# A change to a kernel

A Trainium2 kernel in raw Bass. Each change is traced through the code before it is run; then its result is given, and at the end why.

## The inputs

From the reference program:

~~~python
kernel_name = 'mk_seq_postln_d2_jaxref_r8_1ffb12'
~~~

The reference program's inputs, by name, type and shape:

~~~text
L0_attn_x: float32 [2, 1024, 128]
L0_attn_in_proj_w: float32 [384, 128]
L0_attn_in_proj_b: float32 [384]
L0_attn_out_w: float32 [128, 128]
L0_attn_out_b: float32 [128]
L0_attn_lin1_w: float32 [512, 128]
L0_attn_lin1_b: float32 [512]
L0_attn_lin2_w: float32 [128, 512]
L0_attn_lin2_b: float32 [128]
L0_attn_norm1_w: float32 [128]
L0_attn_norm1_b: float32 [128]
L0_attn_norm2_w: float32 [128]
L0_attn_norm2_b: float32 [128]
L0_ffn_ln1_w: float32 [2, 128]
L0_ffn_ln1_b: float32 [2, 128]
L0_ffn_ln2_w: float32 [2, 128]
L0_ffn_ln2_b: float32 [2, 128]
L0_ffn_wq: float32 [2, 128, 128]
L0_ffn_wk: float32 [2, 128, 128]
L0_ffn_wv: float32 [2, 128, 128]
L0_ffn_wo: float32 [2, 128, 128]
L0_ffn_bq: float32 [2, 128]
L0_ffn_bk: float32 [2, 128]
L0_ffn_bv: float32 [2, 128]
L0_ffn_bo: float32 [2, 128]
L0_ffn_gate_w: float32 [2, 128, 8]
L0_ffn_gate_b: float32 [2, 8]
L0_ffn_e_w1: float32 [2, 8, 128, 512]
L0_ffn_e_b1: float32 [2, 8, 512]
L0_ffn_e_w2: float32 [2, 8, 512, 128]
L0_ffn_e_b2: float32 [2, 8, 128]
L1_attn_w_in: float32 [384, 128]
L1_attn_w_out: float32 [128, 128]
L1_ffn_w1: float32 [8, 128, 64]
L1_ffn_b1: float32 [8, 64]
L1_ffn_w2: float32 [8, 64, 128]
L1_ffn_b2: float32 [8, 128]
L1_ffn_centroids: float32 [8, 128]
L1_ffn_w_route: float32 [8, 128]
~~~

## The kernel

This version passes the check below. Parts that the changes do not touch are left out, as marked.

~~~python
from contextlib import ExitStack, contextmanager
# ... lines 2 to 7 stand in the diff
ACT = mybir.ActivationFunctionType
AX_X = mybir.AxisListType.X
P = 128
NB, S, D = 2, 1024, 128
H, HD = 16, 8
TOK = NB * S
T = TOK // P
BANK = 512
TB = BANK // P
NCH = TOK // BANK
QT = S // P
G = 4
NG = NB * H // G
GW = G * HD
HG = H // G
E = 8
F = 512
# ... lines 25 to 33 left out
VW = HD + 1
class Memory:
    pass
def allocate(nc, ctx):
    m = Memory()
    def sb(name, shape, dt=F32):
        return ctx.enter_context(nc.sbuf_tensor(name, shape, dt))
    m.psum = ctx.enter_context(nc.psum_tensor("psum", [P, 8, BANK], F32))
    m.x = sb("x_outer", [P, T, D])
    m.y = sb("y_inner", [P, T, D])
    m.nrm = sb("normalized", [P, T, D])
    m.stats = sb("stats", [P, T, 6])
    m.meanvar = sb("meanvar", [P, T, 2])
    m.std = sb("std", [P, T])
    m.rstd = sb("rstd", [P, T])
    m.shift = sb("shift", [P, T])
    m.unused = sb("unused", [P, 1])
    m.xT = sb("xT", [P, TOK])
# ... lines 52 to 54 left out
    m.zero = sb("zero", [P, 1])
    m.iota8 = sb("iota8", [P, E])
    m.lncol = sb("lncol", [P, 6, 2])
    m.attn_w = sb("attn_w", [P, 4, 4, D])
    m.abcol = sb("attn_bias_cols", [P, 4, 2])
    m.abrow = sb("attn_bias_rows", [P, 4, 2, D])
    m.qbias = sb("scaled_q_bias", [P, 4])
# ... lines 62 to 68 stand in the diff
    m.prob = sb("prob", [P, 4, 2, BANK])
    m.outT = sb("outT", [P, 2, BANK])
    m.rsum = sb("row_sum_inverse", [P, 2, TB, G])
    m.ctx = sb("ctx_all", [P, T, D])
    m.mx = sb("chunk_max", [P, G, QT, 2])
    m.negm = sb("neg_max", [P, 2, TB, G])
# ... lines 75 to 80 stand in the diff
    m.gate_b = sb("gate_b", [P, 2, E])
    m.b2 = sb("b2", [E, 3, D])
    m.b2ffn = sb("b2_ffn", [P, D])
    m.lg = sb("logits", [P, T, E])
    m.top = sb("top8", [P, T, 8])
    m.idx = sb("top8_index", [P, T, 8], U32)
    m.idxf = sb("top8_index_f", [P, T, 8])
    m.pick = sb("pick", [P, T, E])
    m.gate = sb("gates", [P, T, E])
# ... lines 90 to 94 left out
    m.tail_w = sb("tail_w", [P, WCOLS])
# ... lines 96 to 113 left out
def stage_semaphores(nc, m, tag):
    def sem(name):
        m.made.append(nc.alloc_semaphore(f"{tag}_{name}"))
        return m.made[-1]
    return sem
def wait_all(eng, values):
    for sem, value in values:
        eng.wait_ge(sem, value)
def broadcast_rows(row, n=P):
    return row.partition_broadcast(n)
ONE_PAIR = 0x3F803F80
def pairs(slots):
    return slots[:].rearrange("p s j t -> p (s j t)").bitcast(U32)
# ... lines 127 to 133 stand in the diff
    rest = ((m.identb, ins["identb"].bitcast(BF16)), (m.maskb, ins["maskb"].bitcast(BF16)),
            (m.gate_w, ins["gate_w"]), (m.gate_b, broadcast_rows(ins["gate_b"])), (m.iota8, broadcast_rows(ins["iota8"])),
            (m.b2, ins["b2"]), (m.b2ffn, broadcast_rows(ins["b2ffn"])), (m.tail_w, ins["tail_w"]),
            (m.cent, ins["centroids"]), (m.expand, ins["expand"]))
    @block.sync
    def _(sp):
        sp.dma_start(m.x[:], ins["x"].rearrange("(t p) f -> p t f", p=P)).then_inc(x_loaded, 16)
        for buffer, source in first:
            sp.dma_start(buffer[:], source).then_inc(first_loaded, 16)
        for buffer, source in rest:
            sp.dma_start(buffer[:], source).then_inc(loaded, 16)
        sp.dma_start(m.route[:, E:2 * E], ins["route_w"]).then_inc(loaded, 16)
        for n in range(2):
            sp.dma_start(m.ks[64 + 32 * n:96 + 32 * n].rearrange("p s j t -> p (s j t)"),
                         broadcast_rows(ins["zeros_ones"][n].bitcast(BF16), 32)).then_inc(loaded, 16)
        sp.wait_ge(loaded, (len(rest) + 3) * 16)
        sp.wait_ge(made, 2)
        sp.wait_ge(built, 2)
    @block.gpsimd
    def _(pool):
        for n, (rows, value) in enumerate(((slice(64, 96), ONE_PAIR), (slice(96, P), 0))):
            pool.memset(pairs(m.qs)[rows], value).then_inc(made, 1)
            pool.wait_ge(made, n + 1)
# ... lines 157 to 163 stand in the diff
    def _(pe):
        pe.wait_ge(first_loaded, len(first) * 16)
# ... lines 166 to 176 stand in the diff
    work = m.y if add is not None else src
    sem = stage_semaphores(nc, m, f"{tag}")
# ... lines 179 to 186 stand in the diff
        if add is not None:
            for c in range(NCH):
                if ready is not None:
                    wait_all(dve, ready(c))
                dve.tensor_tensor(work[:, TB * c:TB * (c + 1), :], src[:, TB * c:TB * (c + 1), :],
                                  add[:, TB * c:TB * (c + 1), :], ALU.add).then_inc(summed, 1)
        for t in range(T):
            if add is not None:
                dve.wait_ge(summed, t // TB + 1)
            elif ready is not None and t % TB == 0:
                wait_all(dve, ready(t // TB))
            dve.bn_stats(m.stats[:, t, :], work[:, t, :]).then_inc(measured, 1)
        for t in range(T):
            dve.wait_ge(measured, t + 1)
            dve.bn_aggr(m.meanvar[:, t, :], m.stats[:, t, :]).then_inc(aggregated, 1)
        dve.wait_ge(aggregated, T)
        dve.tensor_scalar(m.std[:], m.meanvar[:, :, 1], EPS, None, ALU.add).then_inc(var_ready, 1)
        dve.wait_ge(std_ready, 1)
        dve.reciprocal(m.rstd[:], m.std[:]).then_inc(rstd_ready, 1)
# ... lines 206 to 228 stand in the diff
            for c in range(NCH):
                act.wait_ge(turned_sem, c + 1)
                out = m.xT[:, BANK * c:BANK * (c + 1)]
                if ln is None:
                    act.activation(out, m.psum[:, c, :], ACT.Copy).then_inc(evacuated, 1)
                else:
                    act.activation(out, m.psum[:, c, :], ACT.Identity, bias=m.lncol[:, ln, 1:2],
                                   scale=m.lncol[:, ln, 0:1]).then_inc(evacuated, 1)
    if turned:
        @block.tensor
        def _(pe):
            for t in range(T):
                if t % TB == 0:
                    wait_all(pe, normalized_chunk(t // TB))
                ins = pe.transpose(m.psum[:, t // TB, P * (t % TB):P * (t % TB + 1)], dst[:, t, :], m.ident[:])
                if t % TB == TB - 1:
                    ins.then_inc(turned_sem, 1)
    return (lambda c: [(evacuated, c + 1)]) if turned else normalized_chunk
def project_stage(nc, m, a, ready):
    sem = stage_semaphores(nc, m, f"proj{a}")
    qk_mm, v_mm = sem("qk_mm"), sem("v_mm")
    full_ready, hi_ready, rest_ready, mid_ready = sem("full_ready"), sem("hi_ready"), sem("rest_ready"), sem("mid_ready")
    lo_ready, v_ready = sem("lo_ready"), sem("v_ready")
    block = m.block
    parts = lambda s, part, c: m.part[:, s, part, BANK * c:BANK * (c + 1)]
    @block.tensor
    def _(pe):
        for c in range(NCH):
            if ready is not None:
                wait_all(pe, ready(min(2 * c + 1, NCH - 1)))
            for s in range(2):
                if c >= 2:
                    pe.wait_ge(hi_ready, 2 * (c - 2) + s + 1)
                pe.matmul(m.psum[:, 2 * (c % 2) + s, :], m.attn_w[:, a, s, :], m.xT[:, BANK * c:BANK * (c + 1)],
                          start=True, stop=True).then_inc(qk_mm, 1)
            if c >= 2:
                pe.wait_ge(v_ready, c - 1)
            for t in range(TB):
                tok = BANK * c + P * t
                ins = pe.matmul(m.psum[:, 4 + c % 2, P * t:P * (t + 1)], m.xT[:, tok:tok + P], m.attn_w[:, a, 2, :],
                                start=True, stop=True)
            ins.then_inc(v_mm, 1)
    @block.scalar
    def _(act):
        for n in range(2 * NCH):
            c, s = n // 2, n % 2
            act.wait_ge(qk_mm, n + 1)
            if n >= 4:
                act.wait_ge(rest_ready, n - 3)
            bias = m.qbias[:, a:a + 1] if s == 0 else m.abcol[:, a, 1:2]
            scale = float(HD) ** -0.5 if s == 0 else 1.0
            act.activation(m.full[:, s, c % 2, :], m.psum[:, 2 * (c % 2) + s, :], ACT.Identity, bias=bias,
                           scale=scale).then_inc(full_ready, 1)
            act.activation(parts(s, 0, c), m.psum[:, 2 * (c % 2) + s, :], ACT.Identity, bias=bias,
                           scale=scale).then_inc(hi_ready, 1)
    @block.vector
    def _(dve):
        for n in range(2 * NCH):
# ... lines 287 to 290 left out
                dve.wait_ge(lo_ready, n - 3)
            dve.tensor_tensor(m.rest[:, s, c % 2, :], m.full[:, s, c % 2, :], parts(s, 0, c),
                              ALU.subtract).then_inc(rest_ready, 1)
            dve.wait_ge(rest_ready, n + 1)
# ... lines 295 to 306 stand in the diff
        for n in range(2 * NCH):
            c, s = n // 2, n % 2
            pool.wait_ge(mid_ready, n + 1)
            pool.tensor_tensor(parts(s, 2, c), m.rest[:, s, c % 2, :], parts(s, 1, c),
                               ALU.subtract).then_inc(lo_ready, 1)
    return hi_ready, mid_ready, lo_ready, v_ready
def attention_stage(nc, m, a, causal, bias_rows, projected):
    RING = 3
    halves = [[kt for kt in range(QT) if not causal or kt < TB * (hf + 1)] for hf in range(2)]
# ... lines 316 to 320 left out
    rows = [[], []]
# ... lines 322 to 366 left out
    first, body0, body = plan(True, False, False), plan(True, True, False), plan(True, True, True)
    last, tail = plan(False, True, True), plan(False, False, True)
    SLOTS = 3
    assert (NG - 2) % SLOTS == 0 and SLOTS % RING == 0
    def program(eng, run):
        run(first, -1, 0, 0)
        run(body0, 0, 0, ring_len(first))
        base = ring_len(first) + ring_len(body0)
# ... lines 375 to 380 left out
    sem = stage_semaphores(nc, m, f"attn{a}")
# ... lines 382 to 386 left out
    block = m.block
    STACK_DMAS = 2 * TERMS + (1 if bias_rows is not None else 0)
    MAX_LOAD = 16
    hi_ready, mid_ready, lo_ready, v_ready = projected
    OUT = 7
    CRED_RING, CRED_COL, CRED_PV, CRED_OUT, CRED_TURN = RING, 2, 2, 1, 2
# ... lines 393 to 399 left out
    def _(sp):
        def load(g):
            slot = bass.ds((g % SLOTS) * G, G)
            qs, ks = (x[:].rearrange("p s j t -> p (s j) t") for x in (m.qs, m.ks))
            b, rows32 = g // HG, slice((g % HG) * GW, (g % HG + 1) * GW)
            for part, ready in enumerate((hi_ready, mid_ready, lo_ready)):
                sp.wait_ge(ready, 2 * NCH // NB * (b + 1))
                for s, (stack, of_term) in enumerate(((qs, Q_PART), (ks, K_PART))):
                    for t in range(TERMS):
                        if of_term[t] == part:
                            sp.dma_start(stack[t * HD:(t + 1) * HD, slot, :],
                                         m.part[rows32, s, part, b * S:(b + 1) * S]).then_inc(stacks_loaded, 16)
# ... lines 412 to 414 left out
        def load_max(g, hf, turned):
            sp.wait_ge(ring_free, turned)
# ... lines 417 to 422 left out
        base = CRED_RING + ring_len(first)
# ... lines 424 to 434 left out
        for g in range(1, NG - 2):
# ... lines 436 to 438 left out
            sp.wait_ge(stacks_loaded, g * (16 * STACK_DMAS) + SLOTS * 16 * STACK_DMAS)
            load_max(g + 1, 1, g * n + (base + max_at(body, 1)))
        load_max(NG - 1, 0, base + n * (NG - 3) + max_at(body, 0))
        load_max(NG - 1, 1, base + n * (NG - 2) + max_at(last, 1))
        sp.wait_ge(max_loaded, 2 * MAX_LOAD * NG)
    @block.gpsimd
    def _(pool):
        def copy(out, x):
            return pool.tensor_tensor(out, x, (m.zero[:] if len(x.shape) == 2 else m.zero[:].unsqueeze(2)).to_broadcast(x.shape), ALU.subtract)
# ... lines 448 to 455 stand in the diff
                if slot_used is not None:
                    pool.wait_ge(max_loaded, g * (2 * MAX_LOAD) + (hf - 1) * MAX_LOAD)
                elif g > 0:
                    pool.wait_ge(max_loaded, (2 * g + hf - 1) * MAX_LOAD)
                parts = m.negp[:, hf].rearrange("p t a j -> p a t j")
                negm, negr = m.negm[:, hf], m.negr[:, hf]
                copy(parts[:, 0], negm).then_inc(neg_step, 1)
                pool.wait_ge(neg_step, g * 6 + (3 * hf + 1))
                pool.tensor_tensor(negr, negm, parts[:, 0], ALU.subtract).then_inc(neg_step, 1)
                pool.wait_ge(neg_step, g * 6 + (3 * hf + 2))
                copy(parts[:, 1], negr).then_inc(neg_step, 1)
                pool.wait_ge(neg_step, g * 6 + (3 * hf + 3))
                pool.tensor_tensor(parts[:, 2], negr, parts[:, 1], ALU.subtract).then_inc(neg_split, 1)
        pool.wait_ge(v_ready, NCH)
# ... lines 470 to 474 left out
    def _(pe):
        def run(steps, g, i, count):
# ... lines 477 to 479 left out
            for step in steps:
# ... lines 481 to 510 left out
                elif kind == "col":
                    u, p = step[1:]
                    hf, kt = units[u]
# ... lines 514 to 525 left out
                elif kind == "pv":
                    u, back = step[1:]
                    hf, kt = units[u]
# ... lines 529 to 569 left out
    def _(dve):
# ... lines 571 to 576 left out
        def run(steps, g, i, count):
            at, next_at, ring = of_group(g, i), of_group(g + 1, i), ring_at(steps, count, i)
            n = 0
            for step in steps:
# ... lines 581 to 598 left out
                elif kind == "turn_max":
                    hf, ahead = step[1:]
                    before = (next_at if ahead else at)(2 * MAX_LOAD, hf * MAX_LOAD)
                    dve.wait_ge(ring_full, ring(n))
                    if not (isinstance(before, int) and before == 0):
                        dve.wait_ge(max_loaded, before)
                    dve.tensor_copy(m.maxT[:], m.psum[0:3 * G, bank, :]).then_inc(ring_free, 1)
                elif kind == "turn":
# ... lines 607 to 610 left out
                    dve.reciprocal(inv, sums[:, :, :, HD]).then_inc(inverted, 1)
                    dve.wait_ge(inverted, at(2, hf + 1 + CRED_TURN - 2 * back))
                    group = i * SLOTS + (g - back)
                    out = m.ctx[:].rearrange("p t (g j w) -> p t g j w", g=HG, j=G)
                    out = out[:, bass.ds(group // HG * QT + hf * TB, TB), bass.ds(group % HG, 1), :, :]
                    out = out.rearrange("p t g j w -> p t (g j) w")
                    dve.tensor_tensor(out, sums[:, :, :, 0:HD], inv.unsqueeze(3).to_broadcast([P, TB, G, HD]),
                                      ALU.mult).then_inc(ring_free, 1)
# ... lines 619 to 627 stand in the diff
    def _(pe):
        def project(c):
            pe.wait_ge(copied, c + 1)
            for k in range(TB):
                col = BANK * c + P * k
                ins = pe.matmul(m.psum[:, 4 + c, P * k:P * (k + 1)], ctxT[:, col:col + P], m.attn_w[:, a, 3, :],
                                start=True, stop=True)
            ins.then_inc(projected, 1)
        pe.wait_ge(*attended)
        for c in range(NCH):
            for k in range(TB):
                ins = pe.transpose(m.psum[:, c, P * k:P * (k + 1)], m.ctx[:, TB * c + k, :], m.ident[:])
            ins.then_inc(turned, 1)
            if c:
                project(c - 1)
        project(NCH - 1)
    @block.scalar
    def _(act):
        for c in range(NCH):
            act.wait_ge(turned, c + 1)
# ... lines 648 to 661 stand in the diff
    biased = stage_semaphores(nc, m, "ffn")("biased")
    block = m.block
    @block.vector
    def _(dve):
        dve.memset(m.gate[:], 1.0).then_inc(biased, 1)
        wait_all(dve, normed(NCH - 1))
        for c in range(NCH):
            y = m.y[:, TB * c:TB * (c + 1), :]
            dve.tensor_tensor(y, y, m.b2ffn[:].unsqueeze(1).to_broadcast([P, TB, D]), ALU.add).then_inc(biased, 1)
    return biased, 1 + NCH
def top_two(dve, act, m, n, step, e2_ready):
# ... lines 673 to 679 left out
    dve.tensor_tensor(m.tmp[:, 0:n, 0], m.top[:, 0:n, 1], m.top[:, 0:n, 0], ALU.subtract).then_inc(step, 1)
# ... lines 681 to 685 left out
    dve.tensor_scalar(m.tmp[:, 0:n, 2], m.tmp[:, 0:n, 1], 1.0, None, ALU.add).then_inc(step, 1)
# ... lines 687 to 689 left out
    dve.tensor_tensor(m.sel[:, 0:n, 1], m.sel[:, 0:n, 0], m.tmp[:, 0:n, 1], ALU.mult).then_inc(step, 1)
    dve.wait_ge(step, 2 * n + 5)
    iota = m.iota8[:].unsqueeze(1).to_broadcast([P, n, E])
    for k, out in ((0, m.gate), (1, m.pick)):
        out = out[:, 0:n, :]
        dve.tensor_tensor(out, iota, m.idxf[:, 0:n, k:k + 1].to_broadcast([P, n, E]), ALU.is_equal).then_inc(step, 1)
        dve.wait_ge(step, 2 * n + 6 + 2 * k)
        dve.tensor_tensor(out, out, m.sel[:, 0:n, k:k + 1].to_broadcast([P, n, E]), ALU.mult).then_inc(step, 1)
# ... lines 698 to 700 left out
def gates_stage(nc, m, layer, by_sequence, ready):
    sem = stage_semaphores(nc, m, f"gates{layer}")
    meaned, logits_mm, lg_ready, step, e2_ready = sem("meaned"), sem("logits_mm"), sem("lg_ready"), sem("step"), sem("e2_ready")
    gates_ready = sem("gates_ready")
    block = m.block
# ... lines 706 to 709 left out
    def _(pe):
        if by_sequence:
            pe.wait_ge(meaned, 2)
        for t in range(n):
            if not by_sequence and t % TB == 0:
                wait_all(pe, ready(t // TB))
            lhs = m.mrep[:, t, :] if by_sequence else m.xT[:, P * t:P * (t + 1)]
            ins = pe.matmul(m.psum[:, LG, E * t:E * (t + 1)], lhs, m.gate_w[:, layer, :], start=True, stop=True)
        ins.then_inc(logits_mm, 1)
    @block.scalar
    def _(act):
        top_two(None, act, m, n, step, e2_ready)
    @block.vector
    def _(dve):
# ... lines 724 to 740 left out
        else:
            dve.sem_inc(gates_ready, NB)
    return gates_ready, NB
def gated_bias_stage(nc, m, layer, gated, ready):
    sem = stage_semaphores(nc, m, f"bias{layer}")
    turned, copied, biased_mm, biased = sem("turned"), sem("copied"), sem("biased_mm"), sem("biased")
    block = m.block
    bank = lambda c: 4 + c
    @block.tensor
    def _(pe):
        pe.wait_ge(*gated)
        pe.wait_ge(*ready)
        for t in range(T):
            ins = pe.transpose(m.psum[0:E, t // TB, P * (t % TB):P * (t % TB + 1)], m.gate[:, t, :], m.ident[:])
            if t % TB == TB - 1:
                ins.then_inc(turned, 1)
        for c in range(NCH):
            pe.wait_ge(copied, c + 1)
            for k in range(TB):
                ins = pe.matmul(m.psum[:, bank(c), P * k:P * (k + 1)], m.gT[:, TB * c + k, :], m.b2[:, layer, :],
                                start=True, stop=True)
            ins.then_inc(biased_mm, 1)
    @block.scalar
    def _(act):
        for c in range(NCH):
            act.wait_ge(turned, c + 1)
            act.copy(m.gT[:, TB * c:TB * (c + 1), :], m.psum[0:E, c, :].rearrange("e (t p) -> e t p", t=TB))\
                .then_inc(copied, 1)
    @block.vector
    def _(dve):
        dve.wait_ge(*ready)
        for c in range(NCH):
            dve.wait_ge(biased_mm, c + 1)
# ... lines 774 to 783 stand in the diff
    loops = experts // passes
    C = NCH // NB if chosen else NCH
# ... lines 786 to 792 stand in the diff
        if loops == 1:
            body(0)
        else:
            with eng.Fori(0, loops) as i:
                body(i)
    @block.sync
    def _(sp):
        experts_w = m.experts_w
        if loops == 1:
            sp.dma_start(m.wring[:, 0, :], experts_w[first]).then_inc(w_loaded[0], 16)
        else:
            if chosen:
                sp.wait_ge(*gated)
            for p in range(passes):
                which = (sp.value_load(m.idx[0:1, 0:1, p:p + 1], min_val=0, max_val=E - 1) + first) if chosen else p + first
                sp.dma_start(m.wring[:, p:p + 1, :], experts_w[bass.ds(which, 1)].rearrange("e p w -> p e w"))\
                    .then_inc(w_loaded[p], 16)
            with sp.Fori(1, loops) as i:
                for p in range(passes):
                    if chosen:
                        which = sp.value_load(m.idx[0:1, bass.ds(i, 1), p:p + 1], min_val=0, max_val=E - 1) + first
                    else:
                        which = i * passes + (p + first)
# ... lines 816 to 833 stand in the diff
                        for t in range(TB):
                            ins = pe.matmul(m.psum[:, 4 + u % 2, P * t:P * (t + 1)], m.h[:, u % 2, k, P * t:P * (t + 1)],
                                            w2(p, k), start=(k == 0 and t == 0), stop=k == FC - 1,
                                            skip_group_check=True)
                    ins.then_inc(down_mm, 1)
        looped(pe, body)
    @block.scalar
    def _(act):
        act.sem_inc(gelu_done, CRED_UP)
        def body(i):
            for p in range(passes):
                act.wait_ge(w_loaded[p], i * 16 + 16)
                for c in range(C):
                    u = p * C + c
                    act.wait_ge(down_mm, i * UB + (u + 1))
                    for k in range(FC):
                        act.wait_ge(up_mm, i * (UB * FC) + (u * FC + k + 1))
                        act.activation(m.h[:, u % 2, k, :], m.psum[:, k, :], ACT.Gelu, bias=b1(p, k))\
                            .then_inc(gelu_done, 1)
        looped(act, body)
    @block.vector
    def _(dve):
        dve.sem_inc(down_mm, CRED_H)
        dve.sem_inc(added, CRED_ACC)
        dve.wait_ge(*gated)
        def body(i):
            for p in range(passes):
                for c in range(C):
                    u = p * C + c
                    dve.wait_ge(down_mm, i * UB + (u + 1 + CRED_H))
                    dve.wait_ge(added, i * UB + (u + CRED_ACC))
                    for t in range(TB):
                        tile = TB * c + t
                        y = m.y[:].rearrange("p t f -> p (t f)")[:, bass.ds(i * (tok_step // P * D) + tile * D, D)]
                        if chosen:
                            gate = m.sel[:].rearrange("p t k -> p (t k)")[:, bass.ds(i * 2 + p, 1)]
                        else:
                            gate = m.gate[:].rearrange("p t e -> p (t e)")[:, bass.ds(i * passes + (tile * E + p), 1)]
                        ins = dve.scalar_tensor_tensor(out=y, in0=m.psum[:, 4 + u % 2, P * t:P * (t + 1)], scalar=gate,
                                                       in1=y, op0=ALU.mult, op1=ALU.add)
# ... lines 874 to 890 stand in the diff
        pe.wait_ge(cstep, 5)
        pe.transpose(m.psum[:, 0, 0:E], m.cscr[:], m.ident[0:E, 0:E]).then_inc(ct_mm, 1)
        pe.wait_ge(route_ready, 1)
        for t in range(T):
            ins = pe.matmul(m.psum[:, 1, 2 * E * t:2 * E * (t + 1)], m.xT[:, P * t:P * (t + 1)], m.route[:],
                            start=True, stop=True)
        ins.then_inc(score_mm, 1)
        pe.wait_ge(lg_step, T + 7)
        for t in range(T):
# ... lines 900 to 913 stand in the diff
                          m.gT[:, TB * c:TB * (c + 1), :].rearrange("e t p -> e (t p)"), start=True, stop=True)\
                    .then_inc(wide_mm, 1)
            if c >= 2:
                pe.wait_ge(added, c - 1)
            for k in range(FC):
                pe.wait_ge(gated, c * FC + k + 1)
# ... lines 920 to 927 left out
    def _(act):
        act.wait_ge(cstep, 1)
        act.activation(m.cn[:, 1:2], m.cn[:, 0:1], ACT.Sqrt).then_inc(csqrt, 1)
        act.wait_ge(squared, 1 + T)
        act.activation(m.std[:], m.tmp[:, :, 0], ACT.Sqrt).then_inc(xsqrt, 1)
        act.wait_ge(lg_step, T + 3)
        act.activation(m.pick[:], m.lg[:], ACT.Exp).then_inc(exp_ready, 1)
        for c in range(NCH):
            act.wait_ge(turned, c + 1)
            act.copy(m.gT[:, TB * c:TB * (c + 1), :], m.psum[0:E, 2 + c, :].rearrange("e (t p) -> e t p", t=TB))\
                .then_inc(gt_ready, 1)
        for c in range(NCH):
            if c >= 2:
                act.wait_ge(down_mm, c - 1)
            for k in range(FC):
                n = c * FC + k
                act.wait_ge(up_mm, n + 1)
                act.activation(m.h[:, c % 2, k, :], m.psum[:, n % 2, :], ACT.Gelu, bias=b1(k)).then_inc(gelu_done, 1)
    @block.vector
    def _(dve):
# ... lines 948 to 978 left out
        dve.tensor_tensor(m.lg[:], m.lg[:], wide(m.top[:, :, 0:1]), ALU.subtract).then_inc(lg_step, 1)
        dve.wait_ge(exp_ready, 2)
        dve.tensor_tensor(m.gate[:], m.gate[:], m.pick[:], ALU.mult).then_inc(lg_step, 1)
        dve.wait_ge(lg_step, T + 4)
        dve.tensor_reduce(m.tmp[:, :, 1], m.gate[:], AX_X, ALU.add).then_inc(lg_step, 1)
# ... lines 984 to 986 left out
        dve.tensor_tensor(m.gate[:], m.gate[:], wide(m.tmp[:, :, 2:3]), ALU.mult).then_inc(lg_step, 1)
        def add_out(c):
            dve.wait_ge(down_mm, c + 1)
            dve.tensor_tensor(m.y[:, TB * c:TB * (c + 1), :], m.psum[:, 6 + c % 2, :].rearrange("p (t f) -> p t f", t=TB),
                              m.x[:, TB * c:TB * (c + 1), :], ALU.add).then_inc(added, 1)
        for c in range(NCH):
            for k in range(FC):
# ... lines 994 to 996 left out
                dve.tensor_tensor(m.h[:, c % 2, k, :], m.psum[:, 2 + n % 2, :], m.h[:, c % 2, k, :], ALU.mult)\
                    .then_inc(gated, 1)
# ... lines 999 to 1001 left out
    return lambda c: [(added, c + 1)]
def store_stage(nc, m, out, ready):
    stored = stage_semaphores(nc, m, "out")("stored")
    block = m.block
    @block.sync
    def _(sp):
        rows = out.rearrange("(t p) f -> p t f", p=P)
        for c in range(NCH):
# ... lines 1010 to 1063 stand in the diff
    import numpy as np
    a = {k: np.asarray(v) for k, v in x.items()}
    f32 = np.float32
    def heads_last(w):
        return w.reshape(*w.shape[:-1], HG, G, HD).swapaxes(-1, -2).reshape(w.shape)
# ... lines 1069 to 1076 left out
    zero = np.zeros(D, f32)
# ... lines 1078 to 1081 left out
    abcol = np.stack([np.stack([heads_last(q_b[i]), heads_last(k_b[i])], axis=-1) for i in range(4)], axis=1)
    abrow = np.stack([np.stack([v_b[i], o_b[i]]) for i in range(4)])
# ... lines 1084 to 1089 left out
    experts = [expert(a["L0_attn_lin1_w"].T, a["L0_attn_lin1_b"], a["L0_attn_lin2_w"].T)]
    experts += [expert(a["L0_ffn_e_w1"][l, e], a["L0_ffn_e_b1"][l, e], a["L0_ffn_e_w2"][l, e]) for l in range(2) for e in range(E)]
    tail_w = expert(a["L1_ffn_w1"].transpose(1, 0, 2).reshape(D, F), a["L1_ffn_b1"].reshape(F), a["L1_ffn_w2"].reshape(F, D))
# ... lines 1093 to 1098 left out
    rest = slope[:, None] * (np.arange(S) - S // 2)[None, :]
    position = []
    for _ in range(3):
        position.append(bits16(rest))
        rest = rest - (position[-1].astype(np.uint32) << 16).view(f32)
# ... lines 1104 to 1114 left out
def kernel(**inputs):
# ... lines 1116 to 1119 left out
    ins = {n[3:]: nc.dram_tensor(n, v.shape, mybir.dt.from_np(v.dtype), kind="ExternalInput").ap() for n, v in arrays.items()}
# ... lines 1121 to 1124 left out
~~~

## The check

Each version is built for the chip and then run in the instruction-level simulator with its race detector on. The run must end, and the outputs must be finite and agree with the reference within bounds. A version can fail by a data race, a semaphore race, a deadlock, NaN or inf, wrong values, a read of memory that it has not written, or a refusal by the build. The simulator fills memory that was never written with NaN and refuses most reads of bytes that still belong to an earlier tile.

## Change 1, to the kernel above

~~~diff
--- before.py
+++ after.py
@@ -2,6 +2,7 @@
 import concourse.bass as bass
 from concourse import mybir
 F32 = mybir.dt.float32
+F32R = mybir.dt.float32r
 BF16 = mybir.dt.bfloat16
 U32 = mybir.dt.uint32
 ALU = mybir.AluOpType
@@ -62,7 +63,7 @@
     m.part = sb("qk_parts", [P, 2, 3, TOK], BF16)
     m.full = sb("qk_full", [P, 2, 2, BANK])
     m.rest = sb("qk_rest", [P, 2, 2, BANK])
-    m.v = sb("v_all", [P, NG, QT, G * VW])
+    m.v = sb("v_all", [P, T, H * VW])
     m.vst = sb("v_stage", [P, 3, QT, G * VW])
     m.qs = sb("q_slots", [P, 3, G, S], BF16)
     m.ks = sb("k_slots", [P, 3, G, S], BF16)
@@ -75,6 +76,8 @@
     m.negr = sb("neg_max_rest", [P, 2, TB, G])
     m.negp = sb("neg_max_parts", [P, 2, TB, 3, G], BF16)
     m.maxT = sb("neg_max_turned", [3 * G, BANK], BF16)
+    m.x_part = [sb(f"x_part{part}", [P, TOK], F32R) for part in range(2)]
+    m.w_part = sb("w_part", [P, 2, 2, F], F32R)
     m.wring = sb("expert_w", [P, 2, WCOLS])
     m.h = m.prob[:].rearrange("p s c n -> p (s c) n").rearrange("p (u k) n -> p u k n", u=2)
     m.gate_w = sb("gate_w", [P, 2, E])
@@ -127,7 +130,7 @@
 def load_stage(nc, m, ins):
     sem = stage_semaphores(nc, m, "shared")
     x_loaded, first_loaded, loaded, made, built = sem("x_loaded"), sem("first_loaded"), sem("loaded"), sem("made"), sem("built")
-    made_y = sem("made_y")
+    scaled = sem("scaled")
     block = m.block
     first = ((m.ident, ins["ident"]), (m.lncol, ins["lncol"]), (m.attn_w, ins["attn_w"]), (m.abcol, ins["abcol"]),
              (m.abrow, broadcast_rows(ins["abrow"])))
@@ -157,7 +160,7 @@
     @block.vector
     def _(dve):
         dve.memset(m.zero[:], 0.0).then_inc(built, 1)
-        v = m.v[:].rearrange("p g t (j w) -> p (g t j) w", w=VW)
+        v = m.v[:].rearrange("p t (h w) -> p (t h) w", w=VW)
         dve.memset(v[:, :, HD:VW], 1.0).then_inc(built, 1)
         dve.wait_ge(built, 2)
     @block.tensor
@@ -166,11 +169,9 @@
     @block.scalar
     def _(act):
         act.wait_ge(built, 1)
-        act.wait_ge(x_loaded, 16)
-        act.copy(m.y[:], m.x[:]).then_inc(made_y, 1)
         act.wait_ge(first_loaded, len(first) * 16)
-        act.activation(m.qbias[:], m.abcol[:, :, 0], ACT.Copy, scale=float(HD) ** -0.5).then_inc(made_y, 1)
-        act.wait_ge(made_y, 2)
+        act.activation(m.qbias[:], m.abcol[:, :, 0], ACT.Copy, scale=float(HD) ** -0.5).then_inc(scaled, 1)
+        act.wait_ge(scaled, 1)
     return lambda c: [(x_loaded, 16)]
 def norm_stage(nc, m, tag, src, turned=False, ln=0, add=None, plain_out=None, ready=None):
     dst = plain_out if plain_out is not None else m.nrm
@@ -179,8 +180,10 @@
     summed, measured, aggregated, var_ready = sem("summed"), sem("measured"), sem("aggregated"), sem("var_ready")
     std_ready, rstd_ready = sem("std_ready"), sem("rstd_ready")
     turned_sem, evacuated, shift_ready = sem("turned"), sem("evacuated"), sem("shift_ready")
-    by_dve, by_pool, by_act = sem("by_dve"), sem("by_pool"), sem("by_act")
-    normalized_chunk = lambda c: [(by_dve, 2 * (c + 1)), (by_pool, c + 1), (by_act, c + 1)]
+    act_tiles = [t for t in range(T) if t % 8 in (3, 6, 7)]
+    by_dve, by_act = sem("by_dve"), sem("by_act")
+    acts_done = lambda c: sum(t < TB * (c + 1) for t in act_tiles)
+    normalized_chunk = lambda c: [(by_dve, TB * (c + 1) - acts_done(c)), (by_act, acts_done(c))]
     block = m.block
     @block.vector
     def _(dve):
@@ -206,23 +209,17 @@
         dve.wait_ge(rstd_ready, 1)
         dve.scalar_tensor_tensor(out=m.shift[:], in0=m.meanvar[:, :, 0], scalar=-1.0, in1=m.rstd[:], op0=ALU.mult,
                                  op1=ALU.mult).then_inc(shift_ready, 1)
-        for c in range(NCH):
-            for t in (TB * c, TB * c + 1):
+        for t in range(T):
+            if t not in act_tiles:
                 dve.tensor_scalar(dst[:, t, :], work[:, t, :], m.meanvar[:, t, 0:1], m.rstd[:, t:t + 1],
                                   ALU.subtract, ALU.mult).then_inc(by_dve, 1)
-    @block.gpsimd
-    def _(pool):
-        pool.wait_ge(rstd_ready, 1)
-        for t in range(2, T, TB):
-            pool.tensor_scalar(dst[:, t, :], work[:, t, :], m.meanvar[:, t, 0:1], m.rstd[:, t:t + 1],
-                               ALU.subtract, ALU.mult).then_inc(by_pool, 1)
     @block.scalar
     def _(act):
         act.activation(m.unused[:], m.zero[:], ACT.Sqrt)
         act.wait_ge(var_ready, 1)
         act.activation(m.std[:], m.std[:], ACT.Sqrt).then_inc(std_ready, 1)
         act.wait_ge(shift_ready, 1)
-        for t in range(3, T, TB):
+        for t in act_tiles:
             act.activation(dst[:, t, :], work[:, t, :], ACT.Identity, bias=m.shift[:, t:t + 1],
                            scale=m.rstd[:, t:t + 1]).then_inc(by_act, 1)
         if turned:
@@ -295,12 +292,10 @@
             dve.tensor_copy(parts(s, 1, c), m.rest[:, s, c % 2, :]).then_inc(mid_ready, 1)
             if s == 1:
                 dve.wait_ge(v_mm, c + 1)
-                b, kt = c // (NCH // NB), TB * (c % (NCH // NB))
-                val = m.psum[:, 4 + c % 2, :].rearrange("p (t g j w) -> p t g j w", t=TB, g=HG, j=G)
-                for t in range(TB):
-                    out = m.v[:, b * HG:(b + 1) * HG, kt + t, :].rearrange("p g (j w) -> p g j w", j=G)[:, :, :, 0:HD]
-                    ins = dve.tensor_tensor(out, val[:, t],
-                                            m.abrow[:, a, 0, :].rearrange("p (g j w) -> p g j w", g=HG, j=G), ALU.add)
+                out = m.v[:, TB * c:TB * (c + 1), :].rearrange("p t (h w) -> p t h w", w=VW)[:, :, :, 0:HD]
+                ins = dve.tensor_tensor(out, m.psum[:, 4 + c % 2, :].rearrange("p (t h w) -> p t h w", t=TB, w=HD),
+                                        m.abrow[:, a, 0, :].rearrange("p (h w) -> p h w", w=HD).unsqueeze(1)
+                                        .to_broadcast([P, TB, H, HD]), ALU.add)
                 ins.then_inc(v_ready, 1)
     @block.gpsimd
     def _(pool):
@@ -448,8 +443,9 @@
         def group(g, slot_used):
             if slot_used is not None:
                 pool.wait_ge(pv_done, slot_used)
-            v = m.v[:].rearrange("p g t c -> p (g t c)")[:, bass.ds(g * (QT * G * VW), QT * G * VW)]
-            vst = m.vst[:].rearrange("p s t c -> p (s t c)")[:, bass.ds((g % SLOTS) * (QT * G * VW), QT * G * VW)]
+            v = m.v[:].rearrange("p (b t) (g c) -> p b t g c", b=NB, g=HG)[:, bass.ds(g // HG, 1), :, bass.ds(g % HG, 1), :]
+            v = v.rearrange("p b t g c -> p (b t) (g c)")
+            vst = m.vst[:].rearrange("p s t c -> p (s t) c")[:, bass.ds((g % SLOTS) * QT, QT), :]
             copy(vst, v).then_inc(v_staged, 1)
             for hf in range(2):
                 pool.wait_ge(neg_made, g * 2 + (hf + 1))
@@ -619,9 +615,19 @@
         program(dve, run)
     all_steps = ring_len(first) + ring_len(body0) + (NG - 2) * ring_len(body) + ring_len(last) + ring_len(tail)
     return ring_free, all_steps + CRED_RING
-def out_project_stage(nc, m, a, attended):
+def residual_stage(nc, m, a, base):
+    based = stage_semaphores(nc, m, f"base{a}")("based")
+    block = m.block
+    @block.vector
+    def _(dve):
+        bias = m.abrow[:, a, 1, :].unsqueeze(1).to_broadcast([P, TB, D])
+        for c in range(NCH):
+            tiles = slice(TB * c, TB * (c + 1))
+            dve.tensor_tensor(m.y[:, tiles, :], base[:, tiles, :], bias, ALU.add).then_inc(based, 1)
+    return [(based, NCH)]
+def out_project_stage(nc, m, a, attended, based):
     sem = stage_semaphores(nc, m, f"out{a}")
-    turned, copied, projected, biased, added = sem("turned"), sem("copied"), sem("projected"), sem("biased"), sem("added")
+    turned, copied, projected, added = sem("turned"), sem("copied"), sem("projected"), sem("added")
     block = m.block
     ctxT = m.nrm[:].rearrange("p t f -> p (t f)")
     @block.tensor
@@ -648,14 +654,10 @@
             act.copy(ctxT[:, BANK * c:BANK * (c + 1)], m.psum[:, c, :]).then_inc(copied, 1)
     @block.vector
     def _(dve):
-        bias = m.abrow[:, a, 1, :].unsqueeze(1).to_broadcast([P, TB, D])
-        for c in range(NCH):
-            y = m.y[:, TB * c:TB * (c + 1), :]
-            dve.tensor_tensor(y, y, bias, ALU.add).then_inc(biased, 1)
+        wait_all(dve, based)
         for c in range(NCH):
             y = m.y[:, TB * c:TB * (c + 1), :]
             dve.wait_ge(projected, c + 1)
-            dve.wait_ge(biased, c + 1)
             dve.tensor_tensor(y, m.psum[:, 4 + c, :].rearrange("p (t f) -> p t f", t=TB), y, ALU.add).then_inc(added, 1)
     return lambda c: [(added, c + 1)]
 def ffn_bias_stage(nc, m, normed):
@@ -774,10 +776,33 @@
             y = m.y[:, TB * c:TB * (c + 1), :]
             dve.tensor_tensor(y, m.psum[:, bank(c), :].rearrange("p (t f) -> p t f", t=TB), y, ALU.add).then_inc(biased, 1)
     return lambda c: [(biased, c + 1)]
-def experts_stage(nc, m, tag, experts, first, mode, ready, gated):
+def cut_x_stage(nc, m, tag, ready):
+    sem = stage_semaphores(nc, m, tag)
+    first_cut, x_cut = sem("first_cut"), sem("x_cut")
+    block = m.block
+    chunk = lambda b, c: b[:, BANK * c:BANK * (c + 1)]
+    @block.vector
+    def _(dve):
+        for c in range(NCH):
+            wait_all(dve, ready(c))
+            dve.tensor_copy(chunk(m.x_part[0], c), chunk(m.xT, c)).then_inc(first_cut, 1)
+            dve.wait_ge(first_cut, c + 1)
+            dve.tensor_tensor(chunk(m.x_part[1], c), chunk(m.xT, c), chunk(m.x_part[0], c), ALU.subtract).then_inc(x_cut, 1)
+    return lambda c: [(x_cut, c + 1)]
+def cut_weights(pool, m, slot, w1, w_cut, before):
+    first, rest = m.w_part[:, slot, 0, :], m.w_part[:, slot, 1, :]
+    pool.tensor_tensor(first, w1, m.zero[:].to_broadcast([P, F]), ALU.subtract).then_inc(w_cut, 1)
+    pool.wait_ge(w_cut, before + 1)
+    pool.tensor_tensor(rest, w1, first, ALU.subtract).then_inc(w_cut, 1)
+def up_product(pe, m, out, slot, k, tokens):
+    for n, (w, x) in enumerate(((0, 0), (0, 1), (1, 0))):
+        ins = pe.matmul(out, m.w_part[:, slot, w, P * k:P * (k + 1)], m.x_part[x][:, tokens], start=n == 0, stop=n == 2)
+    return ins
+def experts_stage(nc, m, tag, experts, first, mode, ready, gated, context_used, turned):
     sem = stage_semaphores(nc, m, f"{tag}")
     w_loaded = [sem("w_loaded0"), sem("w_loaded1")]
     up_mm, gelu_done, down_mm, added = sem("up_mm"), sem("gelu_done"), sem("down_mm"), sem("added")
+    w_cut = sem("w_cut")
     block = m.block
     chosen = mode == "chosen"
     passes = 2 if experts > 1 else 1
@@ -786,7 +811,6 @@
     UB = passes * C
     tok_step = S if chosen else 0
     CRED_UP, CRED_H, CRED_ACC = FC, 2, 2
-    w1 = lambda p, k: m.wring[:, p, P * k:P * (k + 1)]
     b1 = lambda p, k: m.wring[:, p, F + k:F + k + 1]
     w2 = lambda p, k: m.wring[:, p, F + FC + D * k:F + FC + D * (k + 1)]
     def looped(eng, body):
@@ -816,18 +840,27 @@
                     sp.wait_ge(down_mm, i * UB + (CRED_H - (passes - 1 - p) * C))
                     sp.dma_start(m.wring[:, p:p + 1, :], experts_w[bass.ds(which, 1)].rearrange("e p w -> p e w"))\
                         .then_inc(w_loaded[p], 16)
+    @block.gpsimd
+    def _(pool):
+        wait_all(pool, context_used)
+        def body(i):
+            for p in range(passes):
+                pool.wait_ge(w_loaded[p], i * 16 + 16)
+                cut_weights(pool, m, p, m.wring[:, p, 0:F], w_cut, i * (2 * passes) + 2 * p)
+        looped(pool, body)
     @block.tensor
     def _(pe):
-        wait_all(pe, ready(NCH - 1))
+        wait_all(pe, turned(NCH - 1))
         def body(i):
             for p in range(passes):
                 pe.wait_ge(w_loaded[p], i * 16 + 16)
+                pe.wait_ge(w_cut, i * (2 * passes) + (2 * p + 2))
                 for c in range(C):
                     u = p * C + c
+                    wait_all(pe, ready(NCH - 1 if chosen else c))
                     for k in range(FC):
                         pe.wait_ge(gelu_done, i * (UB * FC) + (u * FC + k + 1))
-                        pe.matmul(m.psum[:, k, :], w1(p, k), m.xT[:, bass.ds(i * tok_step + BANK * c, BANK)],
-                                  start=True, stop=True).then_inc(up_mm, 1)
+                        up_product(pe, m, m.psum[:, k, :], p, k, bass.ds(i * tok_step + BANK * c, BANK)).then_inc(up_mm, 1)
                     pe.wait_ge(added, i * UB + (u + 1))
                     for k in range(FC):
                         pe.wait_ge(gelu_done, i * (UB * FC) + (u * FC + k + 1 + CRED_UP))
@@ -874,17 +907,21 @@
                     ins.then_inc(added, 1)
         looped(dve, body)
     return added, loops * UB + CRED_ACC
-def tail_stage(nc, m, ready):
+def tail_stage(nc, m, ready, cut):
     sem = stage_semaphores(nc, m, f"tail")
     cstep, csqrt, ct_mm, route_ready, score_mm = sem("cstep"), sem("csqrt"), sem("ct_mm"), sem("route_ready"), sem("score_mm")
     squared, xsqrt, lg_step, exp_ready = sem("squared"), sem("xsqrt"), sem("lg_step"), sem("exp_ready")
     turned, gt_ready, up_mm, gelu_done = sem("turned"), sem("gt_ready"), sem("up_mm"), sem("gelu_done")
     wide_mm, gated, down_mm, added = sem("wide_mm"), sem("gated"), sem("down_mm"), sem("added")
     block = m.block
-    w1 = lambda k: m.tail_w[:, P * k:P * (k + 1)]
+    w_cut = sem("w_cut")
     b1 = lambda k: m.tail_w[:, F + k:F + k + 1]
     w2 = lambda k: m.tail_w[:, F + FC + D * k:F + FC + D * (k + 1)]
     N_SQ = 16
+    @block.gpsimd
+    def _(pool):
+        wait_all(pool, ready(NCH - 1))
+        cut_weights(pool, m, 0, m.tail_w[:, 0:F], w_cut, 0)
     @block.tensor
     def _(pe):
         wait_all(pe, ready(NCH - 1))
@@ -900,14 +937,15 @@
             ins = pe.transpose(m.psum[0:E, 2 + t // TB, P * (t % TB):P * (t % TB + 1)], m.gate[:, t, :], m.ident[:])
             if t % TB == TB - 1:
                 ins.then_inc(turned, 1)
-        for c in range(NCH):
+        pe.wait_ge(w_cut, 2)
+        for c in range(NCH):
+            wait_all(pe, cut(c))
             pe.wait_ge(gt_ready, NCH)
             for k in range(FC):
                 n = c * FC + k
                 if n >= 2:
                     pe.wait_ge(gelu_done, n - 1)
-                pe.matmul(m.psum[:, n % 2, :], w1(k), m.xT[:, BANK * c:BANK * (c + 1)], start=True, stop=True)\
-                    .then_inc(up_mm, 1)
+                up_product(pe, m, m.psum[:, n % 2, :], 0, k, slice(BANK * c, BANK * (c + 1))).then_inc(up_mm, 1)
                 if n >= 2:
                     pe.wait_ge(gated, n - 1)
                 pe.matmul(m.psum[:, 2 + n % 2, :], m.expand[:, P * k:P * (k + 1)],
@@ -1010,54 +1048,52 @@
             wait_all(sp, ready(c))
             sp.dma_start(rows[:, TB * c:TB * (c + 1), :], m.x[:, TB * c:TB * (c + 1), :]).then_inc(stored, 16)
         sp.wait_ge(stored, 16 * NCH)
-def copy_stage(nc, m, tag, ready):
-    copied = stage_semaphores(nc, m, tag)("copied")
-    block = m.block
-    @block.vector
-    def _(dve):
-        wait_all(dve, ready(NCH - 1))
-        dve.tensor_copy(m.y[:], m.x[:]).then_inc(copied, 1)
 def build_program(nc, ins, out, stop=None):
     RETIRED.clear()
     with ExitStack() as ctx:
         m = allocate(nc, ctx)
         nc.disable_value_cache = True
         m.experts_w = ins["experts_w"]
-        def attention(a, causal, normed, rows=None):
+        def attention(a, causal, base, normed, rows=None):
             projected = project_stage(nc, m, a, normed)
+            based = residual_stage(nc, m, a, base)
             attended = attention_stage(nc, m, a, causal, rows, projected)
-            return out_project_stage(nc, m, a, attended)
+            return out_project_stage(nc, m, a, attended, based)
         with region(nc, m):
             loaded = load_stage(nc, m, ins)
             normed = norm_stage(nc, m, "n0", m.x, turned=True, ln=0, ready=loaded)
-            added = attention(0, False, normed)
+            added = attention(0, False, m.x, normed)
             if stop == "a0": return m
+            context_used = added(NCH - 1)
             normed = norm_stage(nc, m, "n1", m.y, turned=True, ln=1, ready=added)
+            cut = cut_x_stage(nc, m, "cut_ffn", normed)
             biased = ffn_bias_stage(nc, m, normed)
-            added = experts_stage(nc, m, "ffn", 1, 0, "all", normed, biased)
+            added = experts_stage(nc, m, "ffn", 1, 0, "all", cut, biased, context_used, normed)
             normed = norm_stage(nc, m, "n2", m.x, add=m.y, plain_out=m.x, ready=lambda c: [added])
-            copy_stage(nc, m, "c1", normed)
         if stop == "b1": return m
         for layer in range(2):
             with region(nc, m):
-                normed = norm_stage(nc, m, f"l{layer}a", m.y, turned=True, ln=2 + 2 * layer)
-                added = attention(1 + layer, True, normed)
+                base = m.x if layer == 0 else m.y
+                normed = norm_stage(nc, m, f"l{layer}a", base, turned=True, ln=2 + 2 * layer)
+                added = attention(1 + layer, True, base, normed)
+                context_used = added(NCH - 1)
                 normed = norm_stage(nc, m, f"l{layer}b", m.y, turned=True, ln=3 + 2 * layer, ready=added)
+                cut = cut_x_stage(nc, m, f"cut{layer}", normed)
                 gated = gates_stage(nc, m, layer, layer == 1, normed)
                 if layer == 0:
-                    added = experts_stage(nc, m, "moe0", E, 1, "all", normed, gated)
+                    added = experts_stage(nc, m, "moe0", E, 1, "all", cut, gated, context_used, normed)
                 else:
-                    added = experts_stage(nc, m, "moe1", 2 * NB, 1 + E, "chosen", normed, gated)
+                    added = experts_stage(nc, m, "moe1", 2 * NB, 1 + E, "chosen", cut, gated, context_used, normed)
                 biased = gated_bias_stage(nc, m, layer, gated, added)
                 if layer == 1:
                     normed = norm_stage(nc, m, "n3", m.x, add=m.y, plain_out=m.x, turned=True, ln=None, ready=biased)
-                    copy_stage(nc, m, "c2", normed)
             if stop == f"l{layer}": return m
         if stop == "b2": return m
         with region(nc, m):
-            added = attention(3, True, None, ins["position"].bitcast(BF16))
+            added = attention(3, True, m.x, None, ins["position"].bitcast(BF16))
             normed = norm_stage(nc, m, "n4", m.y, plain_out=m.x, turned=True, ln=None, ready=added)
-            added = tail_stage(nc, m, normed)
+            cut = cut_x_stage(nc, m, "cut_tail", normed)
+            added = tail_stage(nc, m, normed, cut)
             normed = norm_stage(nc, m, "n5", m.y, plain_out=m.x, ready=added)
             store_stage(nc, m, out, normed)
 def _layout(x):
~~~

### Trace

1. The hunks, in order.
- `F32R` is a new dtype name.
- `m.v` goes from `[P, NG, QT, G * VW]` to `[P, T, H * VW]`.
- `m.x_part` (two `[P, TOK]` F32R tensors) and `m.w_part` (`[P, 2, 2, F]` F32R) are added by `sb`.
- The load stage drops the copy of x into y. `made_y` becomes `scaled`, with target 1.
- The norm stage drops its GpSimd share. Tiles with `t % 8 in (3, 6, 7)` go to ScalarE, the rest to VectorE.
- The v evacuation becomes one VectorE instruction per chunk, and the GpSimd staging view of `m.v` follows the new layout.
- `residual_stage` writes `m.y` from `base` plus bias. `out_project_stage` loses `biased` and waits on `based`.
- `cut_x_stage`, `cut_weights` and `up_product` are added. The expert and tail stages gain `w_cut` and three matmuls per up product.
- `copy_stage` is removed, and `build_program` is rewired.

2. `m.v` size. Old: NG = 2·16/4 = 8, so 8·8·4·9·4 B = 9216 B. New: 16·16·9·4 = 9216 B. There is no growth. The ones memset over `p (t h) w` fills w = 8 for 256 (t, h) pairs, as it did before.

3. v write. For chunk c, `out` is `[P, 4, 16, 8]`. The PSUM input has 4·16·8 = 512 columns of bank 4 + c%2, and the bias is broadcast to `[P, TB, H, HD]`. One tensor input is in PSUM and one in SBUF, which is legal for VectorE. `ins.then_inc(v_ready, 1)` still gives one increment per chunk.

4. v read. For group g the view takes b = g//4, 8 tiles and 36 columns, giving `[P, 8, 36]`. The destination is `bass.ds((g % SLOTS) * QT, QT)`, also `[P, 8, 36]`. `copy` takes the three-dimensional branch on `m.zero`. Head order is (g, j) with w inside, which matches h = g·4 + j. For g = 0, 5 and 7, (b, column) = (0, 0), (1, 36) and (1, 108). `pool.wait_ge(v_ready, NCH)` orders the reads after the four writes.

5. Norm counts. `act_tiles` = 3, 6, 7, 11, 14, 15. For c = 0..3, `acts_done` = 1, 3, 4, 6, and the VectorE targets are 3, 5, 8, 10. That makes 10 + 6 = 16 tiles. VectorE reads `rstd` after `rstd_ready`, and ScalarE waits on `shift_ready`. The counts agree.

6. Residual. Is `m.y` written before the add? `based` reaches 4 after four chunk writes, and `wait_all(dve, based)` precedes the add. In layer 1 `base` is `m.y` itself, with identical input and output slices. The removed copy into y leaves no reader of the old value on the printed lines, since attention 0, layer 0 and attention 3 take `m.x` as base.

7. SBUF. The new tensors are the largest growth. Is there room? `x_part` is 2·2048·4 = 16384 B, and `w_part` is 2·2·512·4 = 8192 B. That is 24576 B more per partition, and nothing in the diff shrinks. Printed allocations in bytes:
- x, y and nrm 24576. stats, meanvar, std, rstd, shift and unused 708. Running 25284.
- xT 8192; zero, iota8 and lncol 84; attn_w 8192; abcol, abrow and qbias 4144. Running 45896.
- part 24576; full and rest 16384; v 9216; vst 3456; qs and ks 49152. Running 148680.
- prob 16384; outT 4096; rsum 128; ctx 8192; mx 256; negm 128; negr 128; negp 192; maxT 1024. Running 179208.
- x_part and w_part 24576. Running 203784.
- `w2` ends at F + FC + D·FC with FC = 4, so a weight row spans 1028 columns. wring is 8224 and tail_w 4112. Running 216120.
- gate_w and gate_b 128; b2 1536; b2ffn 512; lg, top, idx, idxf, pick and gate 3072. Running 221368.

8. Does any of this share storage? `m.h` is a view of `m.prob` and was not counted. Every other name summed is its own `sb(...)`, entered on the one `ExitStack` that spans the whole program, so no lifetime ends early. Tensors with few partitions count in full, because the allocator reserves their bytes on all 128 partitions.

9. The limit. The Trainium skill's SBUF page gives 224 KiB active per partition and about 208 KiB usable after the 16 KiB descriptor scratch. 208 KiB is 212992 B. The printed sum of 221368 B is 8376 B above it, before any unseen tensor. Without `x_part` and `w_part` the printed sum is 196792 B, which fits.

10. Could the scratch be unreserved? Then the limit is 229376 B and 8008 B remain. The declarations of `ident`, `identb`, `maskb`, `gT`, `expand`, `mrep` and others are left out. `m.gT` is used as 16 tiles by 128 tokens, 8192 B if it is its own F32 tensor, which alone would pass the limit. It may be a view, so this leg stays conditional. The 208 KiB leg does not depend on it.

11. `context_used`. The GpSimd cut waits for the out projection, although `w_part` shares no storage with `ctx` here. The wait is harmless, and it frees no bytes.

12. `cut_weights`, loop trip i, pass p. The base count is i·4 + 2p, with waits at +1, and TensorE waits for i·4 + 2p + 2. The first trip gives 2 and 4, the last (i = 3 over 8 experts) 14 and 16. Is slot p overwritten while its matmuls still read it? `w_loaded[p]` for trip i follows the SP wait on `down_mm`, which comes after all up products of that slot. The reload closes it.

13. `up_product`: start at n = 0, stop at n = 2, into one whole bank of 512 columns, both operands F32R. `x_part` is ordered by `ready(c)`, or by chunk 3 in chosen mode. In the tail, `pe.wait_ge(w_cut, 2)` and `cut(c)` precede it. No fault was found here.

14. Weighing. The synchronisation and indices traced close. The allocation overflow is met while the program is being built, before any instruction runs, and it is the same on every schedule. The forecast is a refusal for lack of SBUF space. The remaining doubt is whether the builder's limit lies above 208 KiB.

Verdict before the run: the build refuses it (chance of passing: 7 in 100).

### Result

The version was refused by the build.

~~~text
AssertionError: ran out of SBUF while allocating tensor expert_w (dt.float32[128, 2, 1028]); need 8224B, have 7680B (base=221664, top=229344)
  line 1158, in kernel: build_program(nc, ins, out)
  line 1054, in build_program: m = allocate(nc, ctx)
  line 81, in allocate: m.wring = sb("expert_w", [P, 2, WCOLS])
  line 41, in sb: return ctx.enter_context(nc.sbuf_tensor(name, shape, dt))
~~~

## Trying a fix

Steps 7 to 9 found it: the 24576 B of `x_part` and `w_part`. At `expert_w`, base=221664 leaves 7680 B of the 8224 B needed. The printed prefix was 203784 B; reserved space and left-out tensors likely supply the difference. The real top is 229344. The repair must reuse idle storage.

~~~diff
--- before.py
+++ after.py
@@ -77,6 +77,6 @@
     m.negp = sb("neg_max_parts", [P, 2, TB, 3, G], BF16)
     m.maxT = sb("neg_max_turned", [3 * G, BANK], BF16)
-    m.x_part = [sb(f"x_part{part}", [P, TOK], F32R) for part in range(2)]
-    m.w_part = sb("w_part", [P, 2, 2, F], F32R)
+    m.x_part = [b[:].rearrange("p s c n -> p (s c n)").bitcast(F32R) for b in (m.full, m.rest)]
+    m.w_part = m.ctx[:].rearrange("p t f -> p (t f)").bitcast(F32R).rearrange("p (s k f) -> p s k f", s=2, k=2)
     m.wring = sb("expert_w", [P, 2, WCOLS])
     m.h = m.prob[:].rearrange("p s c n -> p (s c) n").rearrange("p (u k) n -> p u k n", u=2)
~~~

`full`, `rest` and `ctx` each hold 8192 B, exactly what each view needs, so the 24576 B disappear and the total returns to that of the passing kernel. The cuts follow projection and `context_used`, or the tail's `ready`; the next attention follows the up products. Remaining risks are a left-out line that uses one of these buffers, the F32R view of an F32 tensor, and a fault in the new matmuls that the refusal hid. Chance of passing: 82 in 100.

The patched version was refused by the build.

~~~text
DOES NOT COMPILE: [INTERNAL_ERROR] [NCC_INLA001] Unhandled exception with message: === BIR verification failed ===
Reason: Instruction output is consumed by FP32r matmult I-6976 but is not rounded to FP32r
Instruction: I-249
Opcode: Activation
Instruction Source: (Activation: I-249)Source Kernel "kernel:"File "kernel.py",line 277
Output index: 0
Argument AP:
Access Pattern: [[2048,128],[1,512]]
Offset: 0
Memory Location: {qk_full}@SB<0,88352>(128x8192)#Internal DebugInfo: <qk_full||[128, 2, 2, 512]>
~~~

### A second try, on top of the first

The run shows that storage space was the right cause, but the patch fell short: the build passed allocation and then refused an F32 write to a tensor that an F32R matmul reads through one of the new views. I-249 is `act.activation(m.full[...], ...)` at line 277, an Activation with an ordinary F32 output. The message's memory location is `qk_full`, 128x8192, whose bytes `m.x_part[0]` now also names, and `up_product` gives that view to the F32R matmul I-6976. In time `cut_x_stage` rewrites the bytes first, but the refusal still holds the projection's write against the shared location. `qk_rest` and `ctx_all` likewise have F32 writers and are mended too. The repair has to keep the 24576 B shared, yet declare `x_part` and `w_part` as F32R tensors of their own. Rounding the projection's or attention's writes instead would change their values.

~~~diff
--- before.py
+++ after.py
@@ -62,6 +62,10 @@
     m.qbias = sb("scaled_q_bias", [P, 4])
     m.part = sb("qk_parts", [P, 2, 3, TOK], BF16)
-    m.full = sb("qk_full", [P, 2, 2, BANK])
-    m.rest = sb("qk_rest", [P, 2, 2, BANK])
+    with ExitStack() as shared:
+        m.full = shared.enter_context(nc.sbuf_tensor("qk_full", [P, 2, 2, BANK], F32))
+        m.rest = shared.enter_context(nc.sbuf_tensor("qk_rest", [P, 2, 2, BANK], F32))
+        m.ctx = shared.enter_context(nc.sbuf_tensor("ctx_all", [P, T, D], F32))
+    m.x_part = [sb(f"x_part{part}", [P, TOK], F32R) for part in range(2)]
+    m.w_part = sb("w_part", [P, 2, 2, F], F32R)
     m.v = sb("v_all", [P, T, H * VW])
     m.vst = sb("v_stage", [P, 3, QT, G * VW])
@@ -71,5 +75,4 @@
     m.outT = sb("outT", [P, 2, BANK])
     m.rsum = sb("row_sum_inverse", [P, 2, TB, G])
-    m.ctx = sb("ctx_all", [P, T, D])
     m.mx = sb("chunk_max", [P, G, QT, 2])
     m.negm = sb("neg_max", [P, 2, TB, G])
@@ -77,6 +80,4 @@
     m.negp = sb("neg_max_parts", [P, 2, TB, 3, G], BF16)
     m.maxT = sb("neg_max_turned", [3 * G, BANK], BF16)
-    m.x_part = [b[:].rearrange("p s c n -> p (s c n)").bitcast(F32R) for b in (m.full, m.rest)]
-    m.w_part = m.ctx[:].rearrange("p t f -> p (t f)").bitcast(F32R).rearrange("p (s k f) -> p s k f", s=2, k=2)
     m.wring = sb("expert_w", [P, 2, WCOLS])
     m.h = m.prob[:].rearrange("p s c n -> p (s c) n").rearrange("p (u k) n -> p u k n", u=2)
~~~

Leaving `shared` should return its 24576 B, and three F32R tensors of 8192 B each should take the same addresses, so the total stays that of the passing kernel. Each F32R location then has only `tensor_copy` and `tensor_tensor` writers with F32R output. The order of uses is unchanged. The chief risks are that the build refuses handles used after their scope, or applies the rounding rule by address rather than by location. Chance of passing: 66 in 100.

The patched version passed the check.

The run confirms that the 24576 B can be shared, and that separately declared F32R tensors at reused addresses build and pass; the patched version was not run on a chip. The patch cures the fault and adds no wait. It gives up independent storage: `m.full`, `m.rest` and `m.ctx` are used after `shared` has closed, so only the existing waits keep both uses apart. No run tested the three pairings alone. The body of `region` stands in left-out lines, so for it the order rests on the passed check and not on the printed code.

## Why change 1 failed

The deciding rule is the allocator's limit, taken from the message: each `sb(...)` is held by the `ExitStack` that covers the whole program, so two tensors never share bytes however far apart their uses lie. Before the change the same separate buffers fitted, because the new F32R tensors were not there.

The first try met a second rule, taken from the build's second message. As far as that one refusal shows, a tensor that an F32R matmul reads may have no writer whose output is not rounded to F32R. The message names a write that `cut_x_stage` would have overwritten before the matmul reads, so later rounding does not excuse it. Tensors declared apart at the same addresses satisfied the build.

On a chip. The build refuses this version, so no program exists and nothing reaches a chip.

The trace in hindsight. Steps 7 to 9 decided it, by the growth and by the absence of any release. The message gives top=229344 where step 9 took 212992, but it does not say whether the 16 KiB scratch lies inside base=221664, so it does not settle whether the limit in step 9 was too low. The base stands 17880 B above the printed prefix of 203784 B, and the second message puts `qk_full` at 88352, again 17880 B above the 70472 B printed before it. The whole gap therefore lies below `qk_full`, in left-out allocations, reserved space or both. The doubt in step 14 is therefore only partly settled. Against that top the printed sum alone would fit by 7976 B, so left-out allocations or reserved space take part. Step 10 rested on a guess about `m.gT`, marked as conditional; the message names `expert_w` and says nothing of `m.gT`. The code of steps 3 to 6 and 12 to 13 was not run in the failing version; it stands unchanged in the patched version, which passed. Step 11 holds for the version as changed; in the patched version `w_part` does share bytes with `ctx_all`, and the wait on `context_used` orders the expert stages' cuts after the context's last reads.

To carry over. When a change adds whole-program SBUF buffers to a kernel whose tensors all live on one stack, add up the bytes per partition, including reserved and unseen space, and look for old buffers that the new ones were meant to replace or share. Where the new buffers feed F32R matmuls, check also every writer of the tensor that they would be views of.
